# A change to a kernel

A Trainium2 kernel in raw Bass. Each change is traced through the code before it is run; then its result is given, and at the end why.

## The inputs

The reference program's inputs, by name, type and shape:

~~~text
x: float32 [32, 128, 256]
ctx_1024: float32 [32, 128, 256]
fside_1x16xSxS2_0: float32 [1, 16, 128, 128]
mask_BxS2_bk0: bool [32, 128]
g_xattn: float32 [1]
g_ffn: float32 [1]
L0_xattn_q_w: float32 [256, 256]
L0_xattn_q_b: float32 [256]
L0_xattn_k_w: float32 [256, 256]
L0_xattn_k_b: float32 [256]
L0_xattn_v_w: float32 [256, 256]
L0_xattn_v_b: float32 [256]
L0_xattn_o_w: float32 [256, 256]
L0_xattn_o_b: float32 [256]
L0_ffn_router_w: float32 [8, 256]
L0_ffn_expert_bias: float32 [8]
L0_ffn_w1: float32 [8, 512, 256]
L0_ffn_w3: float32 [8, 512, 256]
L0_ffn_w2: float32 [8, 256, 512]
L0_ffn_sw1: float32 [2, 512, 256]
L0_ffn_sw3: float32 [2, 512, 256]
L0_ffn_sw2: float32 [2, 256, 512]
~~~

## The kernel

This version passes the check below. Parts that the changes do not touch are left out, as marked.

~~~python
from contextlib import ExitStack
import concourse.bass as bass
from concourse import mybir
import numpy as np
ALU = mybir.AluOpType
ACT = mybir.ActivationFunctionType
AX = mybir.AxisListType
F32 = mybir.dt.float32
F16 = mybir.dt.float16
BF16 = mybir.dt.bfloat16
I32 = mybir.dt.int32
U8 = mybir.dt.uint8
P = 128
B, S, D = 32, 128, 256
NH, HD = 16, 16
E, NSH, HID = 8, 2, 512
C = D // P
KC = HID // P
# ... lines 19 to 34 stand in the diff
MASK_Q, MASK_K = 60000.0, -60000.0
MAX_CLAMP = 60000.0
ROW_MASK, ROW_MAX = 64, 96
MASK_Q_TWICE = float(np.array([MASK_Q, MASK_Q], np.float16).view(np.float32)[0])
def build(nc, x, ctxT, bias_q, bias_t, mask, g_att, g_ffn, attw, qkb, vb, ob,
          rw, eb, wall, out):
    es = ExitStack()
    with es:
        def sb(name, shape, dt):
            return es.enter_context(nc.sbuf_tensor(name, shape, dt))
        def sem(name):
            return es.enter_context(nc.semaphore(name))
        xs = sb("xs", [P, B, D], F32)
        stage = sb("stage", [P, 2, CHUNK], F32)
        ident = sb("ident", [P, P], F32)
# ... lines 50 to 52 left out
        zeros = sb("zeros", [P, D], F32)
        mean = sb("mean", [P, B], F32)
        rstd = sb("rstd", [P, B], F32)
        var_eps = sb("var_eps", [P, B], F32)
        std = sb("std", [P, B], F32)
        nmr = sb("nmr", [P, B], F32)
        gates = sb("gates", [P, 2], F32)
        graw = sb("graw", [P, 2], F32)
        rw_f = sb("rw_f", [P, C, E], F32)
        rwh = sb("rwh", [P, C, E], F16)
        rwl = sb("rwl", [P, C, E], F16)
        ebr = sb("ebr", [P, E], F32)
        WBYTES = NCHUNK * CHUNK * 4
# ... lines 66 to 69 left out
        def carve(shape, dt, size):
            n = size
            for k in shape:
                n *= k
            a = arena[:, cursor[0] // 2:(cursor[0] + n) // 2]
            cursor[0] += -(-n // 32) * 32
            assert cursor[0] <= ARENA, cursor[0]
            if dt != F16:
                a = a.bitcast(dt)
            if len(shape) > 1:
                names = "abcd"[:len(shape)]
                a = a.rearrange(f"p ({' '.join(names)}) -> p {' '.join(names)}",
                                **{m: k for m, k in zip(names, shape)})
            return a
        wparts = arena[:, 0:WBYTES // 2]
# ... lines 85 to 88 left out
        QS = [carve([NH, 2 * S], F16, 2) for _ in range(2)]
        KS = [carve([NH, 2 * S], F16, 2) for _ in range(2)]
# ... lines 91 to 114 left out
        awh = carve([4, C, D], F16, 2)
        awl = carve([4, C, D], F16, 2)
        qkbias = carve([4], F32, 4)
        vbr = carve([D], F32, 4)
        obr = carve([D], F32, 4)
# ... lines 120 to 135 stand in the diff
        iota_e = carve([E], F32, 4)
        iota_t = carve([SLOT_TILES], F32, 4)
        sm = carve([12, B], F32, 4)
# ... lines 139 to 145 stand in the diff
        pb = [es.enter_context(nc.psum_tensor(f"bank{i}", [P, 512], F32)) for i in range(8)]
        psT, psQ, psK, psC = pb[0], pb[1], pb[2], pb[3]
        psR = pb[6]
# ... lines 149 to 157 stand in the diff
        idents = sem("idents")
        stage_in = [sem("stage_in0"), sem("stage_in1")]
# ... lines 160 to 164 left out
        zero_out = sem("zero_out")
# ... lines 166 to 212 left out
        def words_high(a):
            return a.bitcast(BF16).rearrange("p (n two) -> p n two", two=2)[:, :, 1]
        def flat(a):
            return a.rearrange("p a b -> p (a b)")
# ... lines 217 to 225 left out
        def weight_parts(w):
            return (wparts[:, bass.ds(w * (2 * CHUNK), CHUNK)],
                    wparts[:, bass.ds(w * (2 * CHUNK) + CHUNK, CHUNK)])
        def lows(n):
            return (n if n <= 2 else 2 if n <= 4 else n - 2) if isinstance(n, int) else n - 2
        def act_high(act, k, slot, dst):
            act.wait_ge(stage_in[slot], k)
            nc.scalar.activation(dst, stage[:, slot, :], ACT.Copy).then_inc(stage_hi, 1)
        def pool_low(pool, n, slot, hi, lo):
            pool.wait_ge(stage_hi, n)
            nc.gpsimd.tensor_tensor(lo, stage[:, slot, :], hi, ALU.subtract).then_inc(stage_lo, 1)
        def pair_loop(eng, body):
# ... lines 238 to 242 left out
            body(NPAIR - 2, 0, NPAIR // 2 - 1)
            body(NPAIR - 1, 1, NPAIR // 2 - 1)
        def known(i):
            return isinstance(i, int)
        def before(i, n):
# ... lines 248 to 257 stand in the diff
        tr_mm = sem("tr_mm")
        th_ready = sem("th_ready")
        tl_ready = sem("tl_ready")
        router_mm = sem("router_mm")
        logit_ready = sem("logit_ready")
# ... lines 263 to 266 left out
        dve_passed = sem("dve_passed")
        pool_passed = sem("pool_passed")
# ... lines 269 to 275 stand in the diff
        hid_ready = sem("hid_ready")
        hlo_ready = sem("hlo_ready")
        y_mm = sem("y_mm")
        y_added = sem("y_added")
        y_copied = sem("y_copied")
        y_out = [sem("y_out0"), sem("y_out1")]
# ... lines 282 to 285 left out
        router_rows = sem("router_rows")
        LN_GROUPS = ((0, 8), (8, B - 8))
        def section(r):
# ... lines 289 to 300 stand in the diff
                n = (b - a) // 2
                body(a, 0, sect, prev, sect, 0)
                body(a + 1, 1, sect, sect, sect, 0)
                with eng.Fori(1, n - 1) as k:
# ... lines 305 to 309 left out
        def _(sp):
            def wait_stage_slot(n):
                sp.wait_ge(stage_hi, n - 1)
                sp.sem_inc(sp_passed, 1)
                sp.wait_ge(stage_lo, lows(n - 1))
            def load_stage(slot, src):
                sp.dma_start(stage[:, slot, :], src).then_inc(stage_in[slot], 16)
            xv = x.rearrange("b s d -> s b d")
            def load_x(q):
                sp.dma_start(xs[:, 8 * q:8 * q + 8, :], xv[:, 8 * q:8 * q + 8, :]).then_inc(x_in[q], 16)
            cv = ctxT.rearrange("(c p) t -> p c t", p=P)
            def load_ctx(i, p):
                sp.dma_start(cf[p].rearrange("p c b t -> p c (b t)"),
                             cv[:, :, bass.ds(i * (2 * S), 2 * S)]).then_inc(ctx_in[p], 16)
# ... lines 324 to 338 left out
            def stack(i, p):
# ... lines 340 to 347 left out
                row = m_scr[bass.ds(2 * i, 2), :].rearrange("b t -> (b t)").partition_broadcast(NH)
                sp.dma_start(KS[p][ROW_MASK:ROW_MASK + 1], row.unsqueeze(0)).then_inc(ks_in[p], 16)
            def max_row(i, p, b):
                sp.wait_ge(mrow_ready, 2 * i + b + 1)
                sp.dma_start(QS[p][ROW_MAX:ROW_MAX + 1, :, b * S:b * S + S], mrow[0:NH, b, :]).then_inc(m_in[b], 16)
# ... lines 353 to 359 left out
            sp.wait_ge(zeroed, 5)
            sp.wait_ge(const_rows, 2)
            sp.wait_ge(mask_out, 16)
# ... lines 363 to 367 left out
            def body(i, p, k):
                if upto(i, NPAIR - 3):
                    sp.wait_ge(ch_ready, i + 1)
                    sp.wait_ge(cl_ready, i + 1)
# ... lines 372 to 376 left out
                wait_stage_slot(FRONT + i)
                load_stage(p, wall[bass.ds(i, 1)].rearrange("a p n -> (a p) n"))
                if upto(i, NPAIR - 2):
                    max_row(i + 1, 1 - p, 0)
            pair_loop(sp, body)
# ... lines 382 to 393 stand in the diff
            def store_out(n, j):
# ... lines 395 to 403 stand in the diff
        def _(pool):
            nc.gpsimd.memset(ident[:, :], 0.0).then_inc(idents, 1)
            nc.gpsimd.memset(ident16[:, :], 0.0).then_inc(idents, 1)
            pool.wait_ge(idents, 2)
            nc.gpsimd.affine_select(out=ident[:, :], in_=ident[:, :], compare_op=ALU.not_equal, fill=1.0,
                                    base=0, pattern=[[-1, P]], channel_multiplier=1).then_inc(idents, 1)
            nc.gpsimd.affine_select(out=ident16[:, :], in_=ident16[:, :], compare_op=ALU.not_equal, fill=1.0,
                                    base=0, pattern=[[-1, P]], channel_multiplier=1).then_inc(idents, 1)
            for t in KS:
                nc.gpsimd.memset(flat(t), 1.0).then_inc(const_rows, 1)
# ... lines 414 to 416 left out
            def context_low(i, p):
# ... lines 418 to 420 left out
                nc.gpsimd.tensor_tensor(cl.rearrange("p c b t -> p (c b t)"), cf[p].rearrange("p c b t -> p (c b t)"),
                                        ch.rearrange("p c b t -> p (c b t)"), ALU.subtract).then_inc(cl_ready, 1)
            for k in range(FRONT + PRE_CHUNKS):
                hi, lo = front_parts(k) if k < FRONT else weight_parts(k - FRONT)
# ... lines 425 to 430 left out
            def add_output_bias(i):
                pool.wait_ge(xn_ready, 2 * i + 2)
                for b in range(2):
                    xb = xs[:, bass.ds(2 * i + b, 1), :].rearrange("p a d -> p (a d)")
                    nc.gpsimd.tensor_tensor(xb, xb, obr, ALU.add).then_inc(xb_ready, 1)
# ... lines 436 to 444 stand in the diff
                                        ALU.subtract).then_inc(prob_lo_pool, 1)
            add_output_bias(0)
            def body(i, p, k):
                if upto(i, NPAIR - 2):
# ... lines 449 to 451 left out
                if upto(i, NPAIR - 3):
                    context_low(i + 2, p)
                prob_low(i, 5)
# ... lines 455 to 465 stand in the diff
            nc.gpsimd.memset(ones, 1.0).then_inc(route_const, 1)
            nc.gpsimd.iota(iota_e, [[1, E]], base=0, channel_multiplier=0,
                           allow_small_or_imprecise_dtypes=True).then_inc(route_const, 1)
            nc.gpsimd.iota(iota_t, [[1, SLOT_TILES]], base=0, channel_multiplier=0,
                           allow_small_or_imprecise_dtypes=True).then_inc(route_const, 1)
            pool.wait_ge(route_const, 4)
# ... lines 472 to 478 stand in the diff
                nc.gpsimd.tensor_copy(slot_idx[p], slots[:, :, bass.ds(j, 1)].rearrange("p s a -> p (s a)"))\
                    .then_inc(idx_ready, 1)
                pool.wait_ge(idx_ready, n + 1)
                pool.sem_inc(pool_passed, 1)
            def scatter(j, p, used):
                pool.wait_ge(srow_made, j + 1)
                indices(j, j, p, scattered, used)
                for s in range(2):
                    nc.gpsimd.indirect_dma_start(
                        xslots, bass.IndirectOffsetOnAxis(ap=slot_idx[p][:, s:s + 1], axis=0),
                        srow[p], None).then_inc(scattered[p], 16)
# ... lines 490 to 515 stand in the diff
                for s in range(2):
                    nc.gpsimd.indirect_dma_start(
                        yg[p][:, s, :], None, yslots,
# ... lines 519 to 529 stand in the diff
                             (mrow_raw[0:B, :], mask), (qkbias, qkb),
                             (vbr, vb.partition_broadcast(P)), (obr, ob.partition_broadcast(P)),
                             (rw_f[:, :, :], rw.rearrange("(c p) e -> p c e", p=P)), (ebr[:, :], eb.partition_broadcast(P))):
                act.dma_start(dst, src).then_inc(const_in, 16)
            act.wait_ge(const_in, 16 * CONSTS)
            nc.scalar.activation(gates[:, :], graw[:, :], ACT.Tanh).then_inc(setup_act, 1)
            nc.scalar.activation(rwh[:, :, :], rw_f[:, :, :], ACT.Copy).then_inc(setup_act, 1)
            def context_high(i, p, k):
# ... lines 538 to 540 left out
                nc.scalar.activation(ch.rearrange("p c b t -> p (c b t)"), cf[p].rearrange("p c b t -> p (c b t)"),
                                     ACT.Copy).then_inc(ch_ready, 1)
            def xn_high(i):
# ... lines 544 to 546 left out
                nc.scalar.activation(xnh, psT[:, :].rearrange("p (b c t) -> p c b t", b=2, c=C),
                                     ACT.Copy).then_inc(xh_ready, 1)
            def proj_high(i, ps, parts, col, mm, sent, ready):
                act.wait_ge(mm, i + 1)
                if before(i, 1):
                    act.wait_ge(sent, 16 * i)
                for m in range(C):
                    nc.scalar.activation(parts[:, 0, m, :], ps[:, bass.ts(m, 2 * S)], ACT.Identity,
                                         bias=qkbias[:, col + m:col + m + 1]).then_inc(ready, 1)
# ... lines 556 to 578 left out
            def normalise(i, group):
# ... lines 580 to 582 left out
                for b in range(2):
                    nc.scalar.activation(xn[:, b, :], xs[:, bass.ds(2 * i + b, 1), :].rearrange("p a d -> p (a d)"),
                                         ACT.Identity, bias=nmr[:, bass.ds(2 * i + b, 1)],
                                         scale=rstd[:, bass.ds(2 * i + b, 1)]).then_inc(xn_ready, 1)
            for k in range(FRONT + PRE_CHUNKS):
                hi, lo = front_parts(k) if k < FRONT else weight_parts(k - FRONT)
# ... lines 589 to 605 left out
            def body(i, p, k):
                def exponentials(ns):
                    for n in ns:
# ... lines 609 to 611 left out
                        nc.scalar.activation(flat(prob[n % 4]), pb[6 + n % 2][:, :], ACT.Exp).then_inc(prob_ready, 1)
# ... lines 613 to 636 left out
            def split_high(r, p, sect=None):
                act.wait_ge(tr_mm, r + 1)
                if not (known(r) and r < 2):
                    if (sect or section(r - 2)) == "R":
# ... lines 641 to 686 stand in the diff
        def _(pe):
            mm = nc.tensor.matmul
            def transpose_xn(i):
# ... lines 690 to 694 left out
                for b in range(2):
                    for c in range(C):
                        k = b * C + c
                        last = nc.tensor.transpose(psT[:, bass.ts(k, P)], xn[:, b, bass.ts(c, P)], ident[:, :])
                last.then_inc(xt_mm, 1)
            def project_qk(ps, j, act_h, act_l, done):
                for m in range(C):
                    for c in range(C):
                        for w, a in ((awh, act_h), (awh, act_l), (awl, act_h)):
                            last = mm(ps[:, bass.ts(m, 2 * S)], w[:, j, c, bass.ts(m, P)],
# ... lines 705 to 707 left out
                last.then_inc(done, 1)
# ... lines 709 to 718 left out
            def project_v(i):
                pe.wait_ge(ql_ready, 2 * i + 2)
                for b in range(2):
# ... lines 722 to 724 left out
                    for c in range(C):
                        for a, w in ((ch, awh), (cl, awh), (ch, awl)):
                            last = mm(o, a[:, c, b, :], w[:, 2, c, :], start=False, stop=(c == C - 1 and w is awl))
                last.then_inc(v_mm, 1)
            def scores(i, p, b, k, half):
# ... lines 730 to 736 left out
                mm(bank[:, :], ident16[:, :], bq_f[:, bass.ts(k, 512)], start=True, stop=False,
                   skip_group_check=True)
                for h in range(QUAD):
                    last = mm(bank[:, bass.ts(h, S)], QS[p][0:ROW_MAX, QUAD * k + h, bass.ts(b, S)],
# ... lines 741 to 869 left out
            transpose_out(NPAIR - 1)
            project_out(NPAIR - 1)
            pe.wait_ge(x1_ready, B)
            def transpose_rows(r, p, sect, half):
# ... lines 874 to 936 stand in the diff
                if sect == "R":
                    pe.wait_ge(route, RANK_STEP)
                elif sect == "E":
                    pe.wait_ge(y_copied, r - 1 - RE)
                else:
                    pe.wait_ge(y_added, r - 1 - R1 if sect == "1" else r - 1 - R2 + HALF)
# ... lines 943 to 947 left out
            shared2 = 3 * 2 * CHUNK
            at_of = {}
            def body(r, p, sect, prev, nxt, k):
                if sect == "E" and p == 0:
                    if known(k) and k < 1:
                        pe.wait_ge(route, ROUTE_STEPS)
                        pe.sem_inc(pe_passed, 1)
# ... lines 955 to 986 stand in the diff
            V.memset(zeros[:, :], 0.0).then_inc(zeroed, 1)
            def clear_stack(p):
                V.memset(flat(QS[p]).bitcast(F32), 0.0).then_inc(zeroed, 1)
                dve.wait_ge(zeroed, 2 * p + 2)
                V.memset(flat(QS[p])[ROW_MASK:ROW_MASK + 1, :].bitcast(F32), MASK_Q_TWICE).then_inc(zeroed, 1)
            clear_stack(0)
            dve.wait_ge(const_in, 16 * CONSTS)
            V.tensor_scalar(mrow16[0:B, :], mrow_raw[0:B, :], MASK_K, None, ALU.mult).then_inc(setup_dve, 1)
            dve.wait_ge(stage_in[0], 16)
            V.tensor_scalar(stage[:, 0, 0:C * D], stage[:, 0, 0:C * D], HD ** -0.5, None, ALU.mult).then_inc(setup_dve, 1)
            V.tensor_scalar(qkbias[:, 0:C], qkbias[:, 0:C], HD ** -0.5, None, ALU.mult).then_inc(setup_dve, 1)
# ... lines 998 to 1003 left out
            def ln_variances(at, count):
# ... lines 1005 to 1011 left out
                V.tensor_scalar(var_eps[:, a], m2, 1.0 / D, EPS, ALU.mult, ALU.add).then_inc(ln_var, 1)
# ... lines 1013 to 1151 left out
            def row(j):
                return xs[:, bass.ds(j, 1), :].rearrange("p a d -> p (a d)")
            def make_rows(dst, j, made):
                V.tensor_scalar(dst, row(j), mean[:, bass.ds(j, 1)], rstd[:, bass.ds(j, 1)],
# ... lines 1156 to 1180 stand in the diff
                step[0] += 1
                ins.then_inc(route, 1)
                dve.wait_ge(route, step[0])
                return step[0]
            ie = iota_e.unsqueeze(1).to_broadcast([P, B, E])
# ... lines 1186 to 1208 left out
            while sh < B:
                V.tensor_copy(bb[:, 0:sh, :], a[:, 0:sh, :]).then_inc(route, 1)
                step[0] += 1
# ... lines 1212 to 1221 stand in the diff
            ca = cnt[:, 3]
            sh = 1
            while sh < E:
                V.tensor_copy(cb[:, 0:sh], ca[:, 0:sh]).then_inc(route, 1)
                step[0] += 1
                link(V.tensor_tensor(cb[:, sh:], ca[:, sh:], ca[:, 0:E - sh], ALU.add))
# ... lines 1228 to 1234 stand in the diff
                link(V.tensor_tensor(rt[:, 8], rt[:, 2 + k], a, ALU.mult))
                link(V.tensor_reduce(sm[:, 6 + k], rt[:, 8], AX.X, ALU.add))
                link(V.tensor_copy(slots[:, k, :], sm[:, 6 + k]))
            link(V.tensor_tensor(te_f, iota_t.unsqueeze(2).to_broadcast([P, SLOT_TILES, E]),
# ... lines 1239 to 1241 left out
            link(V.tensor_scalar(te_s, te_s, float(3 * 2 * CHUNK), None, ALU.mult))
            assert link(V.tensor_copy(te, te_s)) == ROUTE_STEPS
            dve.wait_ge(exp_ready, 1)
            link(V.tensor_scalar(sm[:, 8], sm[:, 5], 1.0, None, ALU.add))
# ... lines 1246 to 1255 stand in the diff
                                       op0=ALU.mult, op1=ALU.add).then_inc(comb_a, 1)
# ... lines 1257 to 1304 stand in the diff
    a = {k: np.asarray(v) for k, v in inputs.items()}
    con = np.ascontiguousarray
# ... lines 1307 to 1341 left out
~~~

## The check

Each version is built for the chip and then run in the instruction-level simulator with its race detector on. The run must end, and the outputs must be finite and agree with the reference within bounds. A version can fail by a data race, a semaphore race, a deadlock, NaN or inf, wrong values, a read of memory that it has not written, or a refusal by the build. The simulator fills memory that was never written with NaN and refuses most reads of bytes that still belong to an earlier tile.

## Change 1, to the kernel above

~~~diff
--- before.py
+++ after.py
@@ -19,16 +19,16 @@
 NPAIR = B // 2
 QUAD = 4
 NQ = NH // QUAD
-SLOT_TILES = 72
-HALF = B // 2
+W = 2 * P
+SLOT_TILES = 40
+HALF = NPAIR // 2
 CHUNK = 1024
 NCHUNK = 3 * (NSH + E)
 PRE_CHUNKS = 0
 ATT_CHUNKS = NPAIR
 EPS = 1e-5
 FRONT = 6
-ZERO_DMAS = NPAIR - 4
-ZERO_ROWS = SLOT_TILES // ZERO_DMAS
+ZERO_ROWS = SLOT_TILES * W // (P * NPAIR)
 LATE_CHUNKS = NCHUNK - NPAIR
 CONSTS = 8
 PICK_STEP, EXP_STEP, RANK_STEP, ROUTE_STEPS = 14, 15, 43, 54
@@ -120,16 +120,17 @@
         mrow_raw = carve([S], U8, 1)
         mrow16 = carve([S], F16, 2)
         cursor[0] = WBYTES
-        rows = [carve([D], F32, 4) for _ in range(2)]
-        xh = [carve([C, P], F16, 2) for _ in range(2)]
-        xl = [carve([C, P], F16, 2) for _ in range(2)]
+        rows = [carve([2, D], F32, 4) for _ in range(2)]
+        xh = [carve([C, W], F16, 2) for _ in range(2)]
+        xl = [carve([C, W], F16, 2) for _ in range(2)]
         sil = [carve([HID], F32, 4) for _ in range(2)]
         hid = [carve([HID], F32, 4) for _ in range(2)]
         hlo = [carve([HID], F16, 2) for _ in range(2)]
-        ysb = [carve([D], F32, 4) for _ in range(2)]
-        srow = [carve([D], F32, 4) for _ in range(2)]
-        yg = [carve([2, D], F32, 4) for _ in range(2)]
-        rt = carve([12, B, E], F32, 4)
+        ysb = [carve([2, D], F32, 4) for _ in range(2)]
+        srow = [carve([D], F32, 4) for _ in range(4)]
+        rt = carve([9, B, E], F32, 4)
+        yg_all = rt[:, 0:8].rearrange("p a b e -> p (a b e)").rearrange("p (n s d) -> p n s d", n=4, s=2)
+        yg = [yg_all[:, 2], yg_all[:, 3]]
         pick = carve([B, E], F16, 2)
         tri = carve([P], F16, 2)
         ones = carve([P], F16, 2)
@@ -139,7 +140,7 @@
         cnt = carve([8, E], F32, 4)
         cnt_i = carve([E], I32, 4)
         slots = carve([2, B], I32, 4)
-        slot_idx = [carve([2], I32, 4) for _ in range(2)]
+        slot_idx = [carve([2], I32, 4) for _ in range(4)]
         te_f = carve([SLOT_TILES, E], F32, 4)
         te_s = carve([SLOT_TILES], F32, 4)
         te = carve([SLOT_TILES], I32, 4)
@@ -149,9 +150,9 @@
         q_scr = nc.dram_tensor("q_scr", (2, 2, D, 2 * S), F16).ap()
         k_scr = nc.dram_tensor("k_scr", (2, 2, D, 2 * S), F16).ap()
         m_scr = nc.dram_tensor("m_scr", (B, S), F16).ap()
-        xslots = nc.dram_tensor("xslots", (SLOT_TILES * P, D), F32).ap()
-        yslots = nc.dram_tensor("yslots", (SLOT_TILES * P, D), F32).ap()
-        ysv = yslots.rearrange("(t p) d -> t p d", p=P)
+        xslots = nc.dram_tensor("xslots", (SLOT_TILES * W, D), F32).ap()
+        yslots = nc.dram_tensor("yslots", (SLOT_TILES * W, D), F32).ap()
+        xsv, ysv = (a.rearrange("(t w p) d -> t p w d", w=2, p=P) for a in (xslots, yslots))
         x_in = [sem(f"x_in{q}") for q in range(4)]
         const_in = sem("const_in")
         const_rows = sem("const_rows")
@@ -248,10 +249,10 @@
             return i >= n if known(i) else True
         def upto(i, n):
             return i <= n if known(i) else True
-        R1, RE, R2 = B, B + HALF, B + HALF + SLOT_TILES
-        RTOT = R2 + (B - HALF)
-        U1, UE, U2 = 0, 2 * HALF, 2 * HALF + SLOT_TILES
-        UTOT = U2 + 2 * (B - HALF)
+        R1, RE, R2 = NPAIR, NPAIR + HALF, NPAIR + HALF + SLOT_TILES
+        RTOT = R2 + (NPAIR - HALF)
+        UE, U2 = 4 * HALF, 4 * HALF + 2 * SLOT_TILES
+        UTOT = U2 + 4 * (NPAIR - HALF)
         route_const = sem("route_const")
         rows_made = sem("rows_made")
         rows_in = [sem("rows_in0"), sem("rows_in1")]
@@ -269,7 +270,7 @@
         pe_passed = sem("pe_passed")
         sp_passed = sem("sp_passed")
         srow_made = sem("srow_made")
-        scattered = [sem("scattered0"), sem("scattered1")]
+        scattered = [sem(f"scattered{n}") for n in range(4)]
         h1_mm = sem("h1_mm")
         h3_mm = sem("h3_mm")
         sil_ready = sem("sil_ready")
@@ -289,12 +290,12 @@
             return "R" if r < R1 else "1" if r < RE else "E" if r < R2 else "2"
         def last_unit(r, sect=None):
             sect = sect or section(r)
-            return {"1": 2 * (r - R1) + 1, "E": r - RE + UE, "2": 2 * (r - R2) + 1 + U2}[sect]
+            return {"1": 4 * (r - R1) + 3, "E": 2 * (r - RE) + UE + 1, "2": 4 * (r - R2) + U2 + 3}[sect]
         def steps(r, sect):
             if sect == "E":
-                return [(r - RE + UE, 1, 1)]
-            u = 2 * (r - R1) if sect == "1" else 2 * (r - R2) + U2
-            return [(u, 1, 0), (u + 1, 0, 1)]
+                return [(2 * (r - RE) + UE + j, j, j == 1) for j in range(2)]
+            u = 4 * (r - R1) if sect == "1" else 4 * (r - R2) + U2
+            return [(u + j, j, j == 3) for j in range(4)]
         def moe_loop(eng, body):
             for a, b, sect, prev, nxt in ((R1, RE, "1", None, "E"), (RE, R2, "E", "1", "2"),
                                           (R2, RTOT, "2", "E", None)):
@@ -382,12 +383,11 @@
             for w in range(PRE_CHUNKS + ATT_CHUNKS, NCHUNK):
                 wait_stage_slot(FRONT + w)
                 load_stage(w % 2, wall[w])
-            for s in range(2):
-                sp.wait_ge(scattered[s], 16 * B)
-            xsv = xslots.rearrange("(t p) d -> t p d", p=P)
+            for s in range(4):
+                sp.wait_ge(scattered[s], 8 * B)
             def load_rows(t, p):
                 sp.wait_ge(tr_mm, t + RE - 1)
-                sp.dma_start(rows[p], xsv[bass.ds(t, 1)].rearrange("a p d -> (a p) d")).then_inc(rows_in[p], 16)
+                sp.dma_start(rows[p], xsv[bass.ds(t, 1)].rearrange("a p w d -> (a p) w d")).then_inc(rows_in[p], 16)
             with sp.Fori(0, SLOT_TILES // 2) as k:
                 load_rows(2 * k, 0)
                 load_rows(2 * k + 1, 1)
@@ -395,9 +395,11 @@
                 sp.wait_ge(comb_b, n + 1)
                 sp.dma_start(out[bass.ds(j, 1)].rearrange("a s d -> (a s) d"), xs[:, bass.ds(j, 1), :].rearrange("p a d -> p (a d)")).then_inc(res_out, 16)
             store_out(0, 0)
-            with sp.Fori(1, HALF) as k:
-                store_out(2 * k - 1, k)
-                store_out(2 * k, k + HALF - 1)
+            store_out(1, 1)
+            with sp.Fori(1, HALF) as m:
+                for n in range(4):
+                    store_out(4 * m - 2 + n, 2 * m + (n if n < 2 else n - 4 + B // 2))
+            store_out(B - 2, B - 2)
             store_out(B - 1, B - 1)
             sp.wait_ge(res_out, 16 * B)
         @block.gpsimd
@@ -436,9 +438,6 @@
             pool.wait_ge(setup_dve, 5)
             zv = xslots.rearrange("(n p r) d -> n p r d", p=P, r=ZERO_ROWS)
             pool.wait_ge(zeroed, 1)
-            def zero_slots(n):
-                pool.dma_start(zv[bass.ds(n, 1)].rearrange("n p r d -> (n p) r d"),
-                               zeros[:, :].unsqueeze(1).to_broadcast([P, ZERO_ROWS, D])).then_inc(zero_out, 16)
             def prob_low(i, n):
                 pool.wait_ge(prob_ready, 8 * i + n + 1)
                 nc.gpsimd.tensor_tensor(flat(prob_lo[n % 4]), flat(prob[n % 4]), words_high(flat(prob[n % 4])),
@@ -455,11 +454,8 @@
                 prob_low(i, 7)
                 hi, lo = weight_parts(i)
                 pool_low(pool, FRONT + i + 1, p, hi, lo)
-                if not known(i):
-                    if p == 0:
-                        zero_slots(2 * k - 2)
-                    else:
-                        zero_slots(2 * k - 1)
+                pool.dma_start(zv[bass.ds(i, 1)].rearrange("n p r d -> (n p) r d"),
+                               zeros[:, :].unsqueeze(1).to_broadcast([P, ZERO_ROWS, D])).then_inc(zero_out, 16)
             pair_loop(pool, body)
             pool.wait_ge(x1_ready, B)
             nc.gpsimd.memset(tri, 1.0).then_inc(route_const, 1)
@@ -472,7 +468,7 @@
             nc.gpsimd.affine_select(out=tri, in_=tri, compare_op=ALU.is_gt, fill=0.0, base=0,
                                     pattern=[[1, P]], channel_multiplier=-1).then_inc(route_const, 1)
             pool.wait_ge(route, ROUTE_STEPS)
-            pool.wait_ge(zero_out, 16 * ZERO_DMAS)
+            pool.wait_ge(zero_out, 16 * NPAIR)
             def indices(n, j, p, users, used):
                 if used is not None:
                     pool.wait_ge(users[p], used)
@@ -490,26 +486,21 @@
             def late_chunk(m, p):
                 hi, lo = weight_parts(m + ATT_CHUNKS)
                 pool_low(pool, m + (FRONT + ATT_CHUNKS + 1), p, hi, lo)
-            late_chunk(0, 0)
-            scatter(0, 0, None)
-            scatter(1, 1, None)
-            late_chunk(1, 1)
-            scatter(2, 0, 32)
-            scatter(3, 1, 32)
+            def turn(k, used, chunks=True):
+                for n in range(4):
+                    if n % 2 == 0 and chunks:
+                        late_chunk(2 * k + n // 2, n // 2)
+                    scatter(4 * k + n, n, used)
+            turn(0, None)
             with pool.Fori(1, LATE_CHUNKS // 2) as k:
-                late_chunk(2 * k, 0)
-                scatter(4 * k, 0, 64 * k)
-                scatter(4 * k + 1, 1, 64 * k)
-                late_chunk(2 * k + 1, 1)
-                scatter(4 * k + 2, 0, 64 * k + 32)
-                scatter(4 * k + 3, 1, 64 * k + 32)
-            for j in range(2 * LATE_CHUNKS, B):
-                scatter(j, j % 2, 32 * (j // 2))
+                turn(k, 32 * k)
+            for k in range(LATE_CHUNKS // 2, B // 4):
+                turn(k, 32 * k, False)
             for s in range(2):
                 pool.wait_ge(y_out[s], 16 * (SLOT_TILES // 2))
             def gather(n, j, p, half):
                 if known(half) and half < 1:
-                    indices(B + n, j, p, scattered, 16 * B)
+                    indices(B + n, j, p, scattered, 8 * B)
                 else:
                     pool.wait_ge(comb_b, n - 1)
                     indices(B + n, j, p, gathered, 32 * half)
@@ -519,11 +510,11 @@
                         bass.IndirectOffsetOnAxis(ap=slot_idx[p][:, s:s + 1], axis=0)).then_inc(gathered[p], 16)
             gather(0, 0, 0, 0)
             gather(1, 1, 1, 0)
-            gather(2, HALF, 0, 1)
-            with pool.Fori(2, HALF) as k:
-                gather(2 * k - 1, k, 1, k - 1)
-                gather(2 * k, k + HALF - 1, 0, k)
-            gather(B - 1, B - 1, 1, HALF - 1)
+            with pool.Fori(1, HALF) as m:
+                for n in range(4):
+                    gather(4 * m - 2 + n, 2 * m + (n if n < 2 else n - 4 + B // 2), n % 2, 2 * m - 1 + n // 2)
+            gather(B - 2, B - 2, 0, B // 2 - 1)
+            gather(B - 1, B - 1, 1, B // 2 - 1)
         @block.scalar
         def _(act):
             for dst, src in ((graw[:, 0:1], g_att.partition_broadcast(P)), (graw[:, 1:2], g_ffn.partition_broadcast(P)),
@@ -641,46 +632,47 @@
                         act.wait_ge(router_mm, r - 1)
                     else:
                         act.wait_ge(h3_mm, last_unit(r - 2, sect) + 1)
-                nc.scalar.activation(flat(xh[p]), pb[7 * p][:, 0:D], ACT.Copy).then_inc(th_ready, 1)
+                nc.scalar.activation(flat(xh[p]), pb[7 * p][:, :], ACT.Copy).then_inc(th_ready, 1)
             def write_rows(r, p):
                 if not (known(r) and r < 2):
                     act.wait_ge(tr_mm, r - 1)
-                nc.scalar.activation(rows[p], xs[:, bass.ds(r, 1), :].rearrange("p a d -> p (a d)"), ACT.Identity,
-                                     bias=nmr[:, bass.ds(r, 1)], scale=rstd[:, bass.ds(r, 1)]).then_inc(router_rows, 1)
+                for t in range(2):
+                    j = bass.ds(2 * r + t, 1)
+                    nc.scalar.activation(rows[p][:, t, :], xs[:, j, :].rearrange("p a d -> p (a d)"), ACT.Identity,
+                                         bias=nmr[:, j], scale=rstd[:, j]).then_inc(router_rows, 1)
             take_roots(3, 0, B)
             act.wait_ge(ln_ready, 3)
             write_rows(0, 0)
             write_rows(1, 1)
             split_high(0, 0)
-            with act.Fori(1, B // 2) as k:
+            with act.Fori(1, NPAIR // 2) as k:
                 write_rows(2 * k, 0)
                 split_high(2 * k - 1, 1, "R")
                 write_rows(2 * k + 1, 1)
                 split_high(2 * k, 0, "R")
-            split_high(B - 1, 1)
+            split_high(NPAIR - 1, 1)
             act.wait_ge(route, EXP_STEP)
             nc.scalar.activation(sm[:, 5, :], sm[:, 4, :], ACT.Exp).then_inc(exp_ready, 1)
             split_high(R1, 0)
             def copy_y(t, p, k):
-                act.wait_ge(y_mm, t + UE + 1)
+                act.wait_ge(y_mm, 2 * t + (UE + 2))
                 if not (known(k) and k < 1):
                     act.wait_ge(y_out[p], 16 * k)
-                nc.scalar.activation(ysb[p], pb[1 + 5 * p][:, 0:D], ACT.Copy).then_inc(y_copied, 1)
+                nc.scalar.activation(flat(ysb[p]), pb[1 + 5 * p][:, :], ACT.Copy).then_inc(y_copied, 1)
                 act.wait_ge(y_copied, t + 1)
-                act.dma_start(ysv[bass.ds(t, 1)].rearrange("a p d -> (a p) d"), ysb[p]).then_inc(y_out[p], 16)
+                act.dma_start(ysv[bass.ds(t, 1)].rearrange("a p w d -> (a p) w d"), ysb[p]).then_inc(y_out[p], 16)
             def body(r, p, sect, prev, nxt, k):
-                for u, first_unit, last in steps(r, sect):
-                    q = p if sect == "E" else 1 - first_unit
+                for u, j, last in steps(r, sect):
                     act.wait_ge(h1_mm, u + 1)
                     if not (known(u) and u < 2):
                         act.wait_ge(hid_ready, u - 1)
-                    nc.scalar.activation(sil[q], pb[2 + 2 * q][:, :], ACT.Silu).then_inc(sil_ready, 1)
+                    nc.scalar.activation(sil[j % 2], pb[2 + 2 * (j % 2)][:, :], ACT.Silu).then_inc(sil_ready, 1)
                     if last and nxt is not None:
                         split_high(r + 1, 1 - p, None if known(r) else sect)
-                    if sect == "1" and last and not (known(r) and r - R1 >= LATE_CHUNKS):
-                        act_high(act, 16 * ((FRONT + ATT_CHUNKS) // 2 + 1) + 16 * k, p,
-                                 weight_parts(r + (ATT_CHUNKS - R1))[0])
-                    if first_unit and prev == "E":
+                    if sect == "1" and j % 2 and not (known(r) and r - R1 >= LATE_CHUNKS // 2):
+                        act_high(act, 16 * ((FRONT + ATT_CHUNKS) // 2 + p + 1) + 32 * k, j // 2,
+                                 weight_parts(2 * r + (ATT_CHUNKS - 2 * R1 + j // 2))[0])
+                    if j == 0 and prev == "E":
                         copy_y(r - 1 - RE, 1 - p, (r - 1 - RE) // 2 if known(r) else k if p else k - 1)
             moe_loop(act, body)
         @block.tensor
@@ -874,63 +866,70 @@
                 if sect == "E":
                     pe.wait_ge(rows_in[p], 16 * (half + 1))
                 elif sect == "R":
-                    pe.wait_ge(router_rows, r + 1)
+                    pe.wait_ge(router_rows, 2 * r + 2)
                 else:
-                    pe.wait_ge(rows_made, r + 1 - R1 if sect == "1" else r + 1 - R2 + HALF)
+                    pe.wait_ge(rows_made, 2 * r + 2 * (1 - R1 if sect == "1" else 1 - R2 + HALF))
                 if not (known(r) and r < 2):
                     pe.wait_ge(tl_ready, r - 1)
                 for c in range(C):
-                    last = nc.tensor.transpose(pb[7 * p][:, bass.ts(c, P)], rows[p][:, bass.ts(c, P)], ident[:, :])
+                    for t in range(2):
+                        last = nc.tensor.transpose(pb[7 * p][:, bass.ts(2 * c + t, P)], rows[p][:, t, bass.ts(c, P)],
+                                                   ident[:, :])
                 last.then_inc(tr_mm, 1)
             def router(r, p):
                 pe.wait_ge(tl_ready, r + 1)
                 if not (known(r) and r < 2):
                     pe.wait_ge(logit_ready, r - 1)
-                for c in range(C):
-                    for a, w in ((xh[p], rwh), (xl[p], rwh), (xh[p], rwl)):
-                        last = mm(pb[2 + p][:, 0:E], a[:, c, :], w[:, c, :],
-                                  start=(c == 0 and a is xh[p] and w is rwh), stop=(c == C - 1 and w is rwl))
+                for t in range(2):
+                    for c in range(C):
+                        for a, w in ((xh[p], rwh), (xl[p], rwh), (xh[p], rwl)):
+                            last = mm(pb[2 + p][:, bass.ts(t, E)], a[:, c, bass.ts(t, P)], w[:, c, :],
+                                      start=(c == 0 and a is xh[p] and w is rwh), stop=(c == C - 1 and w is rwl))
                 last.then_inc(router_mm, 1)
             transpose_rows(0, 0, "R", 0)
             transpose_rows(1, 1, "R", 0)
             router(0, 0)
-            with pe.Fori(1, B // 2) as k:
+            with pe.Fori(1, NPAIR // 2) as k:
                 transpose_rows(2 * k, 0, "R", k)
                 router(2 * k - 1, 1)
                 transpose_rows(2 * k + 1, 1, "R", k)
                 router(2 * k, 0)
-            router(B - 1, 1)
+            router(NPAIR - 1, 1)
             pe.wait_ge(route, PICK_STEP)
             pe.wait_ge(route_const, 5)
-            pe.wait_ge(logit_ready, B)
+            pe.wait_ge(logit_ready, NPAIR)
             mm(psR[:, 0:B * E], tri, flat(pick), start=True, stop=True)
             mm(psR[:, B * E:], ones, flat(pick), start=True, stop=True).then_inc(rank_mm, 1)
             transpose_rows(R1, 0, "1", 0)
-            def up(u, q, p, at):
+            def up(u, q, p, at, g):
                 if not (known(u) and u < 2):
                     pe.wait_ge(hid_ready, u - 1)
                 for j, done in ((0, h1_mm), (1, h3_mm)):
-                    base = at + j * 2 * CHUNK
-                    for m in range(KC):
+                    for m in range(2):
                         for c in range(C):
-                            hi = wparts[:, bass.ds(base + c * HID + m * P, P)]
-                            lo = wparts[:, bass.ds(base + CHUNK + c * HID + m * P, P)]
-                            o = pb[2 + 2 * q + j][:, bass.ts(m, P)]
+                            col = j * 2 * CHUNK + c * HID + (2 * g + m) * P
+                            hi = wparts[:, bass.ds(at + col, P)]
+                            lo = wparts[:, bass.ds(at + (col + CHUNK), P)]
+                            o = pb[2 + 2 * q + j][:, bass.ts(m, W)]
                             mm(o, hi, xh[p][:, c, :], start=(c == 0), stop=False)
                             mm(o, hi, xl[p][:, c, :], start=False, stop=False)
                             last = mm(o, lo, xh[p][:, c, :], start=False, stop=(c == C - 1))
                     last.then_inc(done, 1)
-            def down(u, q, p, at, first, last_unit):
+            def down(u, q, p, at, g, first, last_unit):
                 pe.wait_ge(hlo_ready, u + 1)
-                o = pb[1 + 5 * p][:, 0:D]
                 hi = words_high(hid[q])
-                base = at + 2 * 2 * CHUNK
-                for k in range(KC):
-                    w_hi = wparts[:, bass.ds(base + k * D, D)]
-                    w_lo = wparts[:, bass.ds(base + CHUNK + k * D, D)]
-                    mm(o, hi[:, bass.ts(k, P)], w_hi, start=(first and k == 0), stop=False)
-                    mm(o, hi[:, bass.ts(k, P)], w_lo, start=False, stop=False)
-                    last = mm(o, hlo[q][:, bass.ts(k, P)], w_hi, start=False, stop=(last_unit and k == KC - 1))
+                for t in range(2):
+                    o = pb[1 + 5 * p][:, bass.ts(t, D)]
+                    for m in range(2):
+                        col = 2 * 2 * CHUNK + (2 * g + m) * D
+                        w_hi = wparts[:, bass.ds(at + col, D)]
+                        w_lo = wparts[:, bass.ds(at + (col + CHUNK), D)]
+                        rows_of = bass.ts(2 * m + t, P)
+                        mm(o, hi[:, rows_of], w_hi, start=(first and t == 0 and m == 0), stop=False,
+                           skip_group_check=True)
+                        mm(o, hi[:, rows_of], w_lo, start=False, stop=False, skip_group_check=True)
+                        last = mm(o, hlo[q][:, rows_of], w_hi, start=False, stop=(last_unit and m == 1),
+                                  skip_group_check=True)
                 last.then_inc(y_mm, 1)
             def wait_y_bank(r, sect=None):
                 sect = sect or section(r - 2)
@@ -955,32 +954,28 @@
                         at_of[0], at_of[1] = experts_at(0, 2)
                     else:
                         at_of[-1], at_of[0], at_of[1] = experts_at(2 * k - 1, 3)
-                for j, (u, first, last) in enumerate(steps(r, sect)):
-                    q = p if sect == "E" else j
-                    at = at_of[p] if sect == "E" else j * shared2
-                    if first:
+                for u, j, last in steps(r, sect):
+                    at = at_of[p] if sect == "E" else j // 2 * shared2
+                    if j == 0:
                         pe.wait_ge(tl_ready, r + 1)
-                    if sect == "E":
                         if known(r) and r == RE:
                             pe.wait_ge(stage_hi, FRONT + NCHUNK)
                             pe.wait_ge(stage_lo, lows(FRONT + NCHUNK))
-                            pe.wait_ge(y_added, HALF - 1)
-                        if known(r) and r == RE + 1:
-                            pe.wait_ge(y_added, HALF)
-                    up(u, q, p, at)
+                    up(u, j % 2, p, at, j % 2)
                     if last and nxt is not None:
                         transpose_rows(r + 1, 1 - p, nxt, 0 if nxt != sect else k + p)
                     if j == 1:
                         wait_y_bank(r, None if known(r) else sect)
-                        down(u - 1, 1 - q, p, 0, True, False)
+                    if j:
+                        down(u - 1, (j - 1) % 2, p, at_of[p] if sect == "E" else (j - 1) // 2 * shared2,
+                             (j - 1) % 2, j == 1, False)
                     elif prev == "E":
-                        wait_y_bank(r - 1, None if known(r) else sect)
-                        before_at = at_of[0] if p else at_of[-1] if sect == "E" else at_of[1]
-                        down(u - 1, 1 - q, 1 - p, before_at, True, True)
+                        at = at_of[0] if p else at_of[-1] if sect == "E" else at_of[1]
+                        down(u - 1, 1, 1 - p, at, 1, False, True)
                     elif prev is not None:
-                        down(u - 1, 1 - q, 1 - p, shared2, False, True)
+                        down(u - 1, 1, 1 - p, shared2, 1, False, True)
             moe_loop(pe, body)
-            down(UTOT - 1, 1, 1, shared2, False, True)
+            down(UTOT - 1, 1, 1, shared2, 1, False, True)
         @block.vector
         def _(dve):
             V = nc.vector
@@ -1156,25 +1151,26 @@
                                 ALU.subtract, ALU.mult).then_inc(made, 1)
             def split_low(r, p):
                 dve.wait_ge(th_ready, r + 1)
-                V.tensor_tensor(flat(xl[p]), pb[7 * p][:, 0:D], flat(xh[p]), ALU.subtract).then_inc(tl_ready, 1)
+                V.tensor_tensor(flat(xl[p]), pb[7 * p][:, :], flat(xh[p]), ALU.subtract).then_inc(tl_ready, 1)
             lg = rt[:, 0]
             def logits(r, p):
                 dve.wait_ge(router_mm, r + 1)
-                V.tensor_tensor(lg[:, bass.ds(r, 1), :].rearrange("p a e -> p (a e)"), pb[2 + p][:, 0:E], ebr[:, :],
-                                ALU.add).then_inc(logit_ready, 1)
-            def shared_rows(r, p, j):
+                V.tensor_tensor(lg[:, bass.ds(2 * r, 2), :], pb[2 + p][:, 0:2 * E].rearrange("p (t e) -> p t e", t=2),
+                                ebr[:, :].unsqueeze(1).to_broadcast([P, 2, E]), ALU.add).then_inc(logit_ready, 1)
+            def shared_rows(r, p, n):
                 dve.wait_ge(tr_mm, r - 1)
-                make_rows(rows[p], j, rows_made)
+                for t in range(2):
+                    make_rows(rows[p][:, t, :], 2 * n + t, rows_made)
             dve.wait_ge(stats_done, 2 * B)
             ln_variances(0, B)
             ln_scales(3, 0, B)
-            with dve.Fori(0, B // 2) as k:
+            with dve.Fori(0, NPAIR // 2) as k:
                 for p in range(2):
                     split_low(2 * k + p, p)
                     logits(2 * k + p, p)
             dve.wait_ge(ln_ready, 3)
             shared_rows(R1, 0, 0)
-            dve.wait_ge(logit_ready, B)
+            dve.wait_ge(logit_ready, NPAIR)
             dve.wait_ge(route_const, 5)
             step = [0]
             def link(ins):
@@ -1212,10 +1208,10 @@
                 link(V.tensor_tensor(bb[:, sh:, :], a[:, sh:, :], a[:, 0:B - sh, :], ALU.add))
                 a, bb = bb, a
                 sh *= 2
-            link(V.tensor_scalar(cnt[:, 0], a[:, B - 1, :], float(P - 1), None, ALU.add))
+            link(V.tensor_scalar(cnt[:, 0], a[:, B - 1, :], float(W - 1), None, ALU.add))
             link(V.tensor_tensor(a, a, tot, ALU.subtract))
             link(V.tensor_copy(cnt_i, cnt[:, 0]))
-            link(V.tensor_scalar(cnt_i, cnt_i, 7, None, ALU.logical_shift_right))
+            link(V.tensor_scalar(cnt_i, cnt_i, W.bit_length() - 1, None, ALU.logical_shift_right))
             link(V.tensor_copy(cnt[:, 1], cnt_i))
             ca, cb = cnt[:, 1], cnt[:, 2]
             link(V.tensor_copy(cnt[:, 3], cnt[:, 1]))
@@ -1228,7 +1224,7 @@
                 ca, cb = cb, ca
                 sh *= 2
             link(V.tensor_tensor(cnt[:, 4], ca, cnt[:, 1], ALU.subtract))
-            link(V.tensor_scalar(cnt[:, 5], cnt[:, 4], float(P), None, ALU.mult))
+            link(V.tensor_scalar(cnt[:, 5], cnt[:, 4], float(W), None, ALU.mult))
             link(V.tensor_tensor(a, a, cnt[:, 5].unsqueeze(1).to_broadcast([P, B, E]), ALU.add))
             link(V.tensor_tensor(flat(a), flat(a), psR[:, 0:B * E], ALU.add))
             for k in range(2):
@@ -1246,10 +1242,10 @@
             link(V.reciprocal(sm[:, 9], sm[:, 8]))
             link(V.tensor_scalar(sm[:, 10], sm[:, 9], gates[:, 1:2], None, ALU.mult))
             link(V.tensor_tensor(sm[:, 11], sm[:, 10], sm[:, 5], ALU.mult))
-            def scatter_rows(j, p, half):
-                if not (known(half) and half < 1):
-                    dve.wait_ge(scattered[p], 32 * half)
-                make_rows(srow[p], j, srow_made)
+            def scatter_rows(j, n, used):
+                if used is not None:
+                    dve.wait_ge(scattered[n], used)
+                make_rows(srow[n], j, srow_made)
             def combine(n, j, p, half):
                 dve.wait_ge(gathered[p], 32 * (half + 1))
                 V.scalar_tensor_tensor(out=row(j), in0=yg[p][:, 0, :], scalar=sm[:, 10, bass.ds(j, 1)], in1=row(j),
@@ -1257,48 +1253,53 @@
                 dve.wait_ge(comb_a, n + 1)
                 V.scalar_tensor_tensor(out=row(j), in0=yg[p][:, 1, :], scalar=sm[:, 11, bass.ds(j, 1)], in1=row(j),
                                        op0=ALU.mult, op1=ALU.add).then_inc(comb_b, 1)
-            def add_shared(j, p):
-                V.scalar_tensor_tensor(out=row(j), in0=pb[1 + 5 * p][:, 0:D], scalar=gates[:, 1:2], in1=row(j),
-                                       op0=ALU.mult, op1=ALU.add).then_inc(y_added, 1)
+            def add_shared(n, p):
+                both = xs[:, bass.ds(2 * n, 2), :]
+                V.scalar_tensor_tensor(out=both, in0=pb[1 + 5 * p][:, :].rearrange("p (t d) -> p t d", t=2),
+                                       scalar=gates[:, 1:2], in1=both, op0=ALU.mult, op1=ALU.add).then_inc(y_added, 1)
             shared_rows(R1 + 1, 1, 1)
             split_low(R1, 0)
+            for n in range(4):
+                scatter_rows(n, n, None)
             def body(r, p, sect, prev, nxt, k):
-                for j, (u, first, last) in enumerate(steps(r, sect)):
-                    q = p if sect == "E" else j
+                for u, j, last in steps(r, sect):
+                    q = j % 2
                     dve.wait_ge(h3_mm, u + 1)
                     dve.wait_ge(sil_ready, u + 1)
                     if not (known(u) and u < 2):
                         dve.wait_ge(y_mm, u - 1)
                     V.tensor_tensor(hid[q], sil[q], pb[3 + 2 * q][:, :], ALU.mult).then_inc(hid_ready, 1)
+                    dve.wait_ge(hid_ready, u + 1)
+                    V.tensor_tensor(hlo[q], hid[q], words_high(hid[q]), ALU.subtract).then_inc(hlo_ready, 1)
                     if last and nxt is not None:
                         split_low(r + 1, 1 - p)
-                    dve.wait_ge(hid_ready, u + 1)
-                    V.tensor_tensor(hlo[q], hid[q], words_high(hid[q]), ALU.subtract).then_inc(hlo_ready, 1)
-                    if first and prev in ("1", "2"):
+                    if j == 0 and prev in ("1", "2"):
                         dve.wait_ge(y_mm, u)
                         add_shared(r - 1 - R1 if prev == "1" else r - 1 - R2 + HALF, 1 - p)
-                    if sect == "1" and j == 0:
-                        scatter_rows(2 * r - 2 * R1, 0, r - R1)
-                        scatter_rows(2 * r - (2 * R1 - 1), 1, r - R1)
+                    if sect == "1" and not (known(r) and r == RE - 1):
+                        scatter_rows(4 * r - (4 * R1 - 4 - j), j, 64 * k + (32 * p + 32))
                     if last and sect == "1" and not (known(r) and r + 2 >= RE):
                         shared_rows(r + 2, p, r + 2 - R1)
-                    if sect == "E" and known(r) and r + 2 >= R2:
+                    if last and sect == "E" and known(r) and r + 2 >= R2:
                         shared_rows(r + 2, p, r + 2 - R2 + HALF)
                     if last and sect == "2" and not (known(r) and r + 2 >= RTOT):
                         shared_rows(r + 2, p, r + 2 - R2 + HALF)
                 if sect == "2":
-                    m = r - R2
                     if known(r) and r == R2:
                         combine(0, 0, 0, 0)
+                        combine(1, 1, 1, 0)
                     else:
-                        combine(2 * m - 1, m, 1, m - 1)
-                        dve.wait_ge(y_added, m + HALF)
-                        combine(2 * m, m + HALF - 1, 0, m)
+                        for n in range(4):
+                            if n == 2:
+                                dve.wait_ge(y_added, 2 * k + (p + HALF))
+                            combine(8 * k + (4 * p - 2 + n), 4 * k + (2 * p + (n if n < 2 else n - 4 + B // 2)), n % 2,
+                                    4 * k + (2 * p - 1 + n // 2))
             moe_loop(dve, body)
             dve.wait_ge(y_mm, UTOT)
-            add_shared(B - 1, 1)
-            dve.wait_ge(y_added, B)
-            combine(B - 1, B - 1, 1, HALF - 1)
+            add_shared(NPAIR - 1, 1)
+            dve.wait_ge(y_added, NPAIR)
+            combine(B - 2, B - 2, 0, B // 2 - 1)
+            combine(B - 1, B - 1, 1, B // 2 - 1)
 def kernel(**inputs):
     import concourse.bacc as bacc
     from concourse.bass_utils import run_bass_kernel_spmd
~~~

### Trace

1. The hunks in order.
 - Constants: W=256, SLOT_TILES=40, HALF=8, ZERO_ROWS=40*256/(128*16)=5.
 - Carves: `rows`, `xh`, `xl`, `ysb` double; four `srow`; `rt` has 9 planes; `yg` lies in `rt`; four `slot_idx`.
 - DRAM slots become 10240 rows, with views `(t w p) d`.
 - Section bounds are R1=16, RE=24, R2=64, RTOT=72, with UE=32, U2=112, UTOT=144.
 - `scattered` becomes four semaphores; `last_unit`/`steps` give 4 units per shared pair and 2 per slot tile.
 - SP: scattered waits, row loads, stores.
 - Pool: zero DMAs in every pair body, `turn`, gathers.
 - ACT: `write_rows`, `copy_y`, `act_high` positions.
 - PE: transposes, router, `up`, `down`, y-bank waits.
 - DVE: logits, shared rows, counts, scatter rows, combine, add_shared.

2. Do 40 tiles hold all assignments? There are 32*128*2=8192. With 8 experts, the worst sum of ceilings is floor((8192+8*255)/256)=39. The count adds W-1=255, shifts by `W.bit_length() - 1`=8 and multiplies by 256, all consistent.

3. Is `xslots` fully zeroed? `zv` has p=128 and r=5, so n=16; `pool.dma_start(zv[bass.ds(i, 1)]` runs for i=0..15. Pool waits `zero_out, 16 * NPAIR` before any scatter. That is the full count, so completion is covered.

4. Space from `cursor[0] = WBYTES`. Old, rows to rt: 2048+1024+1024+4096+4096+2048+2048+2048+4096+12288=34816. New: 4096+2048+2048+4096+4096+2048+4096+4096+9216=35840. That is +1024. `te_f` falls from 2304 to 1280, `te_s`, `te` and `iota_t` fall 128 each, and `slot_idx` adds 64. The total shrinks. Printed code uses `rt` planes 0, 2+k and 8, all below 9; the planes used in lines 1186 to 1208 are left out.

5. Is `yg` over `rt` safe? `rt[:, 0:8]` has 2048 floats = 4*2*256; `yg` takes n=2,3, which are planes 4 to 7. The printed DVE reads of `rt` end inside the route chain. Pool passes `pool.wait_ge(route, ROUTE_STEPS)` before scatters and gathers, and later printed DVE work reads `sm`. So the gathers write after the last visible reader.

6. Router. Transpose block `2 * c + t` gives 4*128=512 columns, matching `xh` as [C, W]. `router_rows` needs 2r+2, and `write_rows` increments twice per r. Both t groups share bank 2+p: the second start clears bits after the first group finished, and the PSUM page says bits are cleared, not data. Logits read 16 columns of it. `up` enters banks 2..5 only after `logit_ready, NPAIR`.

7. `up`/`down` layout. A unit holds m=0,1 at m*256, so `rows_of = bass.ts(2 * m + t, P)` picks token half t. Weight rows 2g+m match both products. In `down`, start occurs only at t=0, m=0 of the first unit. Does t=1 then add onto old data? The Trainium skill's PSUM page says `first_mm` clears the whole bank's bits, so columns 256..511 are overwritten first. The second unit passes first=False and accumulates. Tile weights: j=1 uses `at_of[p]`, the deferred one uses at_of[0], at_of[-1] or at_of[1], each naming the previous tile.

8. Are y banks free? `wait_y_bank` comes at j==1 before the first `down`. r=24 wants y_added 7 (pair 6, same bank), r=25 wants 8, r=26 wants y_copied 1, r=64 wants 39, r=66 wants y_added 9. Each equals the release of r-2. For r=16 and 17, RANK_STEP releases psR. The removed y_added waits at RE belong to a `down` that is now covered here.

9. Unit buffers. `up(u)` waits hid_ready u-1, `hid` waits y_mm u-1, and `sil` waits hid_ready u-1; these are reuse distance two with q=j%2. From r=18 on, `split_high(r)` waits for h3 of `last_unit(r-2)`: 4(r-R1)+3, 2(r-RE)+33 or 4(r-R2)+115, each right in its section. `copy_y` waits 2t+34, just after unit 2t+33.

10. Scatter rows. DVE makes rows 0..3 first, then row 4(r-16)+4+j for r=16..22, reaching 31. Waits are 64k+32p+32: r=16 wants 32, r=19 (k=1,p=1) wants 128, r=22 (k=3) wants 224, which are whole turns. Can a later scatter meet the wait early? No: `srow_made` must rise first. Pool turns 0..6 carry 14 chunks, turn 7 none. Each semaphore ends at 256 = 8*B. Row 0 is made before add_shared(0) at r=17, and later rows lead likewise.

11. Does this deadlock? At r=16, j=0, DVE waits scattered[0]≥32. Pool needs chunk 0, which ACT gives at j=1 after h1_mm 2. PE's `up(1)` has no DVE wait. At j=2, DVE waits on scattered[2], needing chunk 1 from ACT at j=3, after `split_high(17)`. PE needs hid_ready 2 for `up(3)` and rows_made 4 for the transpose; DVE has given 3 and 4. At r=17, `up(5)` needs hid_ready 4 and DVE stands at 5; `transpose_rows(18)` needs rows_made 6, made at the end of r=16. The cycle does not close. `act_high` values 16*(12+p)+32k match 11 earlier loads per slot plus 2k+p+1.

12. Row buffers. SP's `load_rows` waits tr_mm t+23, after tile r=t+22 was transposed. DVE's `shared_rows(64)` at r=62 waits tr_mm 63, and rows_made 18 is what PE asks. Last r=71 is made at r=69 as pair 15.

13. Gathers and combines. Indices 4m-2+n with rows 2m, 2m+1, 2m+14, 2m+15 for m=1..7, plus 0, 1, 30, 31, cover all 32 once. The half is N//2. Gather N waits comb_b N-1, so `yg` was consumed. At r=64+m the y_added wait is m+8, pair m+7 being the newest needed. For pairs 0..7, DVE's own adds reached PE through y_added≥8 at r=25, and h3_mm and y_mm waits follow. SP stores use the same order.

14. Are operands legal? DVE `add_shared` has one PSUM input; logits has one. Writes of 512 fp32 fit one bank. Pool touches no PSUM. `xsv[...]` as `(a p) w d` keeps partitions in dim 0.

15. Weighing: no printed line fails. The riskiest new access is the gather into `yg` over `rt`, closed by `pool.wait_ge(route, ROUTE_STEPS)`; next is the scattered wait inside the unit loop, closed in step 11. The residue is `rt` planes in the left-out lines. The forecast is a pass.

Verdict before the run: it passes the check (chance of passing: 82 in 100).

### Result

The version passed the check.

## Why change 1 passed

A near version deadlocked:

~~~text
DeadlockException: Deadlock detected!
simulate(): machine quiescent with 7 timeline(s) still parked — deadlock:
  Core 0: PL waits for DVE, DVE waits for ACT, ACT waits for PE, PE waits for SP, SP waits for PL.
  The program has branches, so an instruction said to be still to come may never run.
  Core 0: PL is stuck at I-917 (EventSemaphore, just before kernel.py:475): srow_made (Sem182) is 31 and must be >= 32. DVE I-9453 (TensorScalarPtr, kernel.py:1150) would add 1, but comes 1 instruction after I-9451, where DVE is stuck.
[cut]
~~~

From that version to this one:

~~~diff
--- before.py
+++ after.py
@@ -1260,4 +1260,6 @@
             shared_rows(R1 + 1, 1, 1)
             split_low(R1, 0)
+            for n in range(4):
+                scatter_rows(n, n, None)
             def body(r, p, sect, prev, nxt, k):
                 for u, j, last in steps(r, sect):
@@ -1275,6 +1277,6 @@
                         dve.wait_ge(y_mm, u)
                         add_shared(r - 1 - R1 if prev == "1" else r - 1 - R2 + HALF, 1 - p)
-                    if sect == "1":
-                        scatter_rows(4 * r - (4 * R1 - j), j, None if known(k) and 2 * k + p < 1 else 64 * k + 32 * p)
+                    if sect == "1" and not (known(r) and r == RE - 1):
+                        scatter_rows(4 * r - (4 * R1 - 4 - j), j, 64 * k + (32 * p + 32))
                     if last and sect == "1" and not (known(r) and r + 2 >= RE):
                         shared_rows(r + 2, p, r + 2 - R1)
~~~

The fragile place is the entry to the expert section. SP loads tile 0 only after `sp.wait_ge(scattered[s], 8 * B)` on all four semaphores, so all 32 rows must be scattered first. PE's `transpose_rows` for r=24 waits on `rows_in`, ACT's `split_high` on `tr_mm`, and DVE's `split_low(r + 1, 1 - p)` on `th_ready`. That `split_low` sits in r=23, j=3, before the scatter line.

The near version made row 4(r-16)+j there, so row 31 came after the `split_low` that needed it. Its message shows this: `srow_made` is 31 and must be 32, with the ring PL, DVE, ACT, PE, SP. The message does not name DVE's own wait; it is likely `th_ready`.

This version makes rows 0 to 3 before the loop, then row 4(r-16)+4+j under `not (known(r) and r == RE - 1)`. Row 31 is made at r=22, j=3, where the preceding `split_low(23)` needs only shared rows. The new wait there does not close a ring either. At r=22, j=2, `scattered[2]` ≥ 224 needs chunk 13, which ACT splits at j=3. PE's `up(27)` needs `hid_ready` 26, and DVE has given 27.

The rule comes from the code's waits and the message: every row must be made before DVE waits for an expert tile.

On a chip. No chip run of this version is shown, and a pass in the simulator leaves that open.

The trace in hindsight. The forecast was right. Steps 10 and 11 carry the verdict: step 10 counts row 31 at r=22, and step 11 follows the scatter waits at r=16 and r=17. Neither reaches the section boundary, where `split_low(24)` depends on all 32 scatters through SP, PE and ACT. "The cycle does not close" was thus shown for the first trips only, and step 15 leans on it while ranking the `yg` overlay first. Step 5 rests on left-out readers of `rt`, and step 8 on unprinted readers of `psR`. The pass settles both for the simulator, as well as the space total of step 4.

To carry over. When production of rows is interleaved with a consumer loop whose next section waits for all of them, trace the last trip before that section. The last row must be made ahead of the producer engine's first wait that depends on the complete set.
